# Rework of the first block's start-up: weight and column transposes, key batches before the loop, and the schedule of the remaining ones

A Trainium2 kernel in Tile, reviewed for correctness before it was run.

## The reference

~~~python
import numpy as np
import jax
import jax.numpy as jnp
def _softmax(x, axis=-1):
    return jax.nn.softmax(x, axis=axis)
def _gelu(x):
    return jax.nn.gelu(x, approximate=True)
def _silu(x):
    return jax.nn.silu(x)
def _sigmoid(x):
    return jax.nn.sigmoid(x)
def _layernorm(x, axis=-1, eps=1e-5):
    m = jnp.mean(x, axis=axis, keepdims=True)
    v = jnp.var(x, axis=axis, keepdims=True)
    return (x - m) / jnp.sqrt(v + eps)
def _scatter_add(tgt, idx, src, axis=0):
    return tgt.at[idx].add(src)
def _segment_sum(src, seg, n):
    return jax.ops.segment_sum(src, seg, n)
kernel_name = 'mk_conv_seq_d2_conv_nhwc96_6575f0'
def setup_inputs(seed: int = 0):
    np.random.seed(seed)
    _w = jnp.asarray
    def _rec_inputs():
        import jax
        import jax.numpy as jnp
        _gk = jax.random.key(seed)
        x = -0.0001732 + 1 * jax.random.normal(jax.random.fold_in(_gk, 1), (4, 128, 96, 96), jnp.float32)
        return x
    x = _rec_inputs()
    def _L0_conv_setup():
        import jax, jax.numpy as jnp
        import numpy as np
        B, C, CI, H, W = (4, 128, 64, 96, 96)
        SS = 2
        BN_EPS = 1e-05
        def conv1x1(x, w, b):
            return jnp.einsum('bchw,oc->bohw', x, w) + b[None, :, None, None]
        def maxpool2(x):
            b, c, h, w = x.shape
            return x.reshape(b, c, h // 2, 2, w // 2, 2).max(axis=(3, 5))
        key = jax.random.key(seed)
        ks = jax.random.split(key, 12)
        s_in = 1.0 / np.sqrt(C)
        s_ci = 1.0 / np.sqrt(CI)
        return {'x': jax.random.normal(ks[0], (B, C, H, W), jnp.float32), 'g_w': jax.random.normal(ks[1], (CI, C), jnp.float32) * s_in, 'g_b': jax.random.normal(ks[2], (CI,), jnp.float32) * 0.01, 'theta_w': jax.random.normal(ks[3], (CI, C), jnp.float32) * s_in, 'theta_b': jax.random.normal(ks[4], (CI,), jnp.float32) * 0.01, 'phi_w': jax.random.normal(ks[5], (CI, C), jnp.float32) * s_in, 'phi_b': jax.random.normal(ks[6], (CI,), jnp.float32) * 0.01, 'W_w': jax.random.normal(ks[7], (C, CI), jnp.float32) * s_ci, 'W_b': jax.random.normal(ks[8], (C,), jnp.float32) * 0.01, 'bn_gamma': jax.random.normal(ks[9], (C,), jnp.float32) * 0.1 + 1.0, 'bn_beta': jax.random.normal(ks[10], (C,), jnp.float32) * 0.1, 'bn_mean': jax.random.normal(ks[11], (C,), jnp.float32) * 0.1, 'bn_var': jax.random.uniform(jax.random.fold_in(key, 99), (C,), jnp.float32, 0.5, 1.5)}
    _L0_conv_all = _L0_conv_setup()
    _L0_conv_in = {k: v for k, v in _L0_conv_all.items() if k in ('g_w', 'g_b', 'theta_w', 'theta_b', 'phi_w', 'phi_b', 'W_w', 'W_b', 'bn_gamma', 'bn_beta', 'bn_mean', 'bn_var', )}
    del _L0_conv_all
    def _L1_conv_setup():
        import jax, jax.numpy as jnp
        import numpy as np
        B, C, CI, H, W = (4, 128, 64, 96, 96)
        SS = 2
        BN_EPS = 1e-05
        def conv1x1(x, w, b):
            return jnp.einsum('bchw,oc->bohw', x, w) + b[None, :, None, None]
        def maxpool2(x):
            b, c, h, w = x.shape
            return x.reshape(b, c, h // 2, 2, w // 2, 2).max(axis=(3, 5))
        key = jax.random.key(seed)
        ks = jax.random.split(key, 12)
        s_in = 1.0 / np.sqrt(C)
        s_ci = 1.0 / np.sqrt(CI)
        return {'x': jax.random.normal(ks[0], (B, C, H, W), jnp.float32), 'g_w': jax.random.normal(ks[1], (CI, C), jnp.float32) * s_in, 'g_b': jax.random.normal(ks[2], (CI,), jnp.float32) * 0.01, 'theta_w': jax.random.normal(ks[3], (CI, C), jnp.float32) * s_in, 'theta_b': jax.random.normal(ks[4], (CI,), jnp.float32) * 0.01, 'phi_w': jax.random.normal(ks[5], (CI, C), jnp.float32) * s_in, 'phi_b': jax.random.normal(ks[6], (CI,), jnp.float32) * 0.01, 'W_w': jax.random.normal(ks[7], (C, CI), jnp.float32) * s_ci, 'W_b': jax.random.normal(ks[8], (C,), jnp.float32) * 0.01, 'bn_gamma': jax.random.normal(ks[9], (C,), jnp.float32) * 0.1 + 1.0, 'bn_beta': jax.random.normal(ks[10], (C,), jnp.float32) * 0.1, 'bn_mean': jax.random.normal(ks[11], (C,), jnp.float32) * 0.1, 'bn_var': jax.random.uniform(jax.random.fold_in(key, 99), (C,), jnp.float32, 0.5, 1.5)}
    _L1_conv_all = _L1_conv_setup()
    _L1_conv_in = {k: v for k, v in _L1_conv_all.items() if k in ('g_w', 'g_b', 'theta_w', 'theta_b', 'phi_w', 'phi_b', 'W_w', 'W_b', 'bn_gamma', 'bn_beta', 'bn_mean', 'bn_var', )}
    del _L1_conv_all
    return {
        "x": x,
        "L0_conv_g_w": _L0_conv_in["g_w"],
        "L0_conv_g_b": _L0_conv_in["g_b"],
        "L0_conv_theta_w": _L0_conv_in["theta_w"],
        "L0_conv_theta_b": _L0_conv_in["theta_b"],
        "L0_conv_phi_w": _L0_conv_in["phi_w"],
        "L0_conv_phi_b": _L0_conv_in["phi_b"],
        "L0_conv_W_w": _L0_conv_in["W_w"],
        "L0_conv_W_b": _L0_conv_in["W_b"],
        "L0_conv_bn_gamma": _L0_conv_in["bn_gamma"],
        "L0_conv_bn_beta": _L0_conv_in["bn_beta"],
        "L0_conv_bn_mean": _L0_conv_in["bn_mean"],
        "L0_conv_bn_var": _L0_conv_in["bn_var"],
        "L1_conv_g_w": _L1_conv_in["g_w"],
        "L1_conv_g_b": _L1_conv_in["g_b"],
        "L1_conv_theta_w": _L1_conv_in["theta_w"],
        "L1_conv_theta_b": _L1_conv_in["theta_b"],
        "L1_conv_phi_w": _L1_conv_in["phi_w"],
        "L1_conv_phi_b": _L1_conv_in["phi_b"],
        "L1_conv_W_w": _L1_conv_in["W_w"],
        "L1_conv_W_b": _L1_conv_in["W_b"],
        "L1_conv_bn_gamma": _L1_conv_in["bn_gamma"],
        "L1_conv_bn_beta": _L1_conv_in["bn_beta"],
        "L1_conv_bn_mean": _L1_conv_in["bn_mean"],
        "L1_conv_bn_var": _L1_conv_in["bn_var"],
    }
def reference(x, L0_conv_g_w, L0_conv_g_b, L0_conv_theta_w, L0_conv_theta_b, L0_conv_phi_w, L0_conv_phi_b, L0_conv_W_w, L0_conv_W_b, L0_conv_bn_gamma, L0_conv_bn_beta, L0_conv_bn_mean, L0_conv_bn_var, L1_conv_g_w, L1_conv_g_b, L1_conv_theta_w, L1_conv_theta_b, L1_conv_phi_w, L1_conv_phi_b, L1_conv_W_w, L1_conv_W_b, L1_conv_bn_gamma, L1_conv_bn_beta, L1_conv_bn_mean, L1_conv_bn_var):
    import jax
    import jax.numpy as jnp
    def _L0_conv_ref(x, g_w, g_b, theta_w, theta_b, phi_w, phi_b, W_w, W_b, bn_gamma, bn_beta, bn_mean, bn_var):
        import jax, jax.numpy as jnp
        import numpy as np
        B, C, CI, H, W = (4, 128, 64, 96, 96)
        SS = 2
        BN_EPS = 1e-05
        def conv1x1(x, w, b):
            return jnp.einsum('bchw,oc->bohw', x, w) + b[None, :, None, None]
        def maxpool2(x):
            b, c, h, w = x.shape
            return x.reshape(b, c, h // 2, 2, w // 2, 2).max(axis=(3, 5))
        b = x.shape[0]
        g_x = maxpool2(conv1x1(x, g_w, g_b)).reshape(b, CI, -1).transpose(0, 2, 1)
        theta_x = conv1x1(x, theta_w, theta_b).reshape(b, CI, -1).transpose(0, 2, 1)
        phi_x = maxpool2(conv1x1(x, phi_w, phi_b)).reshape(b, CI, -1)
        f = jnp.einsum('bqc,bck->bqk', theta_x, phi_x)
        attn = jax.nn.softmax(f, axis=-1)
        y = jnp.einsum('bqk,bkc->bqc', attn, g_x)
        y = y.transpose(0, 2, 1).reshape(b, CI, H, W)
        W_y = conv1x1(y, W_w, W_b)
        inv = bn_gamma * jax.lax.rsqrt(bn_var + BN_EPS)
        W_y = W_y * inv[None, :, None, None] + (bn_beta - bn_mean * inv)[None, :, None, None]
        return W_y + x
    def _L1_conv_ref(x, g_w, g_b, theta_w, theta_b, phi_w, phi_b, W_w, W_b, bn_gamma, bn_beta, bn_mean, bn_var):
        import jax, jax.numpy as jnp
        import numpy as np
        B, C, CI, H, W = (4, 128, 64, 96, 96)
        SS = 2
        BN_EPS = 1e-05
        def conv1x1(x, w, b):
            return jnp.einsum('bchw,oc->bohw', x, w) + b[None, :, None, None]
        def maxpool2(x):
            b, c, h, w = x.shape
            return x.reshape(b, c, h // 2, 2, w // 2, 2).max(axis=(3, 5))
        b = x.shape[0]
        g_x = maxpool2(conv1x1(x, g_w, g_b)).reshape(b, CI, -1).transpose(0, 2, 1)
        theta_x = conv1x1(x, theta_w, theta_b).reshape(b, CI, -1).transpose(0, 2, 1)
        phi_x = maxpool2(conv1x1(x, phi_w, phi_b)).reshape(b, CI, -1)
        f = jnp.einsum('bqc,bck->bqk', theta_x, phi_x)
        attn = jax.nn.softmax(f, axis=-1)
        y = jnp.einsum('bqk,bkc->bqc', attn, g_x)
        y = y.transpose(0, 2, 1).reshape(b, CI, H, W)
        W_y = conv1x1(y, W_w, W_b)
        inv = bn_gamma * jax.lax.rsqrt(bn_var + BN_EPS)
        W_y = W_y * inv[None, :, None, None] + (bn_beta - bn_mean * inv)[None, :, None, None]
        return W_y + x
    def _gn(v, G=32, eps=1e-5):
        B_, H_, W_, C_ = v.shape
        g = v.reshape(B_, H_, W_, G, C_ // G)
        m = jnp.mean(g, axis=(1, 2, 4), keepdims=True)
        s = jnp.var(g, axis=(1, 2, 4), keepdims=True)
        return ((g - m) / jnp.sqrt(s + eps)).reshape(v.shape)
    def _ln_c(v, eps=1e-6):
        m = jnp.mean(v, axis=-1, keepdims=True)
        s = jnp.var(v, axis=-1, keepdims=True)
        return (v - m) / jnp.sqrt(s + eps)
    def _ln_t(v, eps=1e-5):
        m = jnp.mean(v, axis=-1, keepdims=True)
        s = jnp.var(v, axis=-1, keepdims=True)
        return (v - m) / jnp.sqrt(s + eps)
    def _to_tokens(v):
        B_, H_, W_, C_ = v.shape
        return v.reshape(B_, H_ * W_, C_)
    def _from_tokens(t, like):
        return t.reshape(like.shape)
    x = _L0_conv_ref(x, L0_conv_g_w, L0_conv_g_b, L0_conv_theta_w, L0_conv_theta_b, L0_conv_phi_w, L0_conv_phi_b, L0_conv_W_w, L0_conv_W_b, L0_conv_bn_gamma, L0_conv_bn_beta, L0_conv_bn_mean, L0_conv_bn_var)
    x = _L1_conv_ref(x, L1_conv_g_w, L1_conv_g_b, L1_conv_theta_w, L1_conv_theta_b, L1_conv_phi_w, L1_conv_phi_b, L1_conv_W_w, L1_conv_W_b, L1_conv_bn_gamma, L1_conv_bn_beta, L1_conv_bn_mean, L1_conv_bn_var)
    return x
~~~

## The kernel before

This version passed the check below.

Parts that the change does not touch are left out, as marked.

~~~python
from contextlib import ExitStack
import concourse.bass as bass
import concourse.tile as tile
from concourse import mybir
from concourse.bass import ts
from concourse.masks import make_identity
from concourse._compat import with_exitstack
F32 = mybir.dt.float32
I32 = mybir.dt.int32
AF = mybir.ActivationFunctionType
ALU = mybir.AluOpType
AX = mybir.AxisListType
PSUM = bass.MemoryType.PSUM
P = 128
B, C, CI, H, W = 4, 128, 64, 96, 96
HW = H * W
NK = (H // 2) * (W // 2)
QT = 512
NQ = HW // QT
KT = 128
NKT = NK // KT
GT = 6
CC = 4 * W
MC = 384
NMC = NK // MC
BN_EPS = 1e-5
PARAMS = ["g_w", "g_b", "theta_w", "theta_b", "phi_w", "phi_b", "W_w", "W_b",
          "bn_gamma", "bn_beta", "bn_mean", "bn_var"]
PT = 2 * QT
NP = HW // PT
KB = 2
NB = NKT // KB
FIRST = 6
NU = 4
UB = 3
UN = 4 * W
UK = UN // 4
TB = NKT // 2
STEPS = (8, 9, 11, 12, 14, 17, 20, 23)
THETAS = 6
ALONE = (1, 10)
LOADS = (4, 12)
STORE = 3
DRAIN = 15
FOLDS = (8, 9, 11, 12, 15), (17, 18, 20, 21, 24)
HALVES = (11, 1)
SOON = 8
NORM, PROJECT = (1, 11), (3, 13)
PREPARE = (1, 4, 10)
SQ = 32
EXPS = 5
WARM = (5, 3)
CYCLE = 2 * NB
ORDER = ((0, 0), (1, 0), (0, 1), (2, 0), (1, 1), (3, 0), (2, 1), (3, 1))
SHIFT = 35.0
SUM_MIN, SUM_MAX = 1e-20, 1e30
@with_exitstack
def shifted_blocks(ctx: ExitStack, tc: tile.TileContext, x: bass.AP, layers, out: bass.AP, flag):
    nc = tc.nc
    const = ctx.enter_context(tc.tile_pool(name="const", bufs=1))
    prep = ctx.enter_context(tc.tile_pool(name="prep", bufs=1))
    xp = ctx.enter_context(tc.tile_pool(name="xp", bufs=3))
    kvp = ctx.enter_context(tc.tile_pool(name="kvp", bufs=2))
    work = ctx.enter_context(tc.tile_pool(name="work", bufs=2))
    rowp = ctx.enter_context(
        tc.tile_pool(name="rowp", bufs=2, space=bass.MemoryType.DRAM)
    )
    ps_sc = ctx.enter_context(tc.tile_pool(name="ps_sc", bufs=2, space=PSUM))
    ps_av = ctx.enter_context(tc.tile_pool(name="ps_av", bufs=1, space=PSUM))
    ps_misc = ctx.enter_context(tc.tile_pool(name="ps_misc", bufs=2, space=PSUM))
# ... lines 71 to 73 left out
    kept = const.tile([P, UN], F32, name="kept")
    ident, first_rows, late_rows = (kept[:, ts(i, P)] for i in range(3))
    make_identity(nc, ident)
    eps = const.tile([P, 1], F32, name="eps")
    nc.vector.memset(eps, BN_EPS)
    nshift = const.tile([P, 1], F32, name="nshift")
    nc.vector.memset(nshift, -SHIFT)
    ones = const.tile([P, CI], F32, name="ones")
    nc.vector.memset(ones, 1.0)
    notes = const.tile([P, len(ORDER) * NP + 1, 2], F32, name="notes")
    nc.vector.memset(notes, 0.0)
    stage = const.tile([P, NK], F32, name="stage")
    pooled = const.tile([P, 2, UB * UK], F32, name="pooled")
    sums = [const.tile([P, 2, UN], F32, name=f"sums_{i}") for i in range(2)]
    parts = const.tile([P, SQ], F32, name="parts")
    nc.vector.memset(parts, 1.0)
    limits = const.tile([P, 2], F32, name="limits")
    for i, limit in enumerate((SUM_MAX, 1.0 / SUM_MIN)):
        nc.vector.memset(limits[:, i : i + 1], limit)
    def new_x(b):
        return xp.tile([C, HW], F32, tag="x", name=f"x_{b}")
# ... lines 95 to 104 left out
    def transposed(src, rows, cols, name, ps=None):
        if ps is None:
            ps = ps_misc.tile([P, QT], F32, tag="misc", name=f"{name}_ps")
        nc.tensor.transpose(ps[:cols, :rows], src, ident[:rows, :rows])
        t = const.tile([cols, rows], F32, name=name)
        nc.vector.tensor_copy(t, ps[:cols, :rows])
        return t
    def turned(dst, src):
        squares = [(i, j) for i in range(src.shape[0] // SQ) for j in range(src.shape[1] // SQ)]
        def step(some):
            for i, j in some:
                nc.vector.transpose(dst[ts(j, SQ), ts(i, SQ)], src[ts(i, SQ), ts(j, SQ)])
        return [lambda n=n: step(squares[n : n + 4]) for n in range(0, len(squares), 4)]
    class Layer:
        def __init__(self, l, p):
            self.l, self.p, self.col = l, p, {}
        def load_gphi(self, engines):
            self.gphi_nat = prep.tile([2 * CI, C], F32, tag="gphi_nat", name=f"gphi_nat_{self.l}")
            for i, key in enumerate(("g", "phi")):
                engines[i].dma_start(out=self.gphi_nat[ts(i, CI), :], in_=self.p[f"{key}_w"])
        def load_theta(self, engine):
            self.theta_nat = prep.tile([CI, C], F32, tag="theta_nat", name=f"theta_nat_{self.l}")
            engine.dma_start(out=self.theta_nat, in_=self.p["theta_w"])
        def load_W(self, engine):
            self.W_nat = prep.tile([C, CI], F32, tag="W_nat", name=f"W_nat_{self.l}")
            engine.dma_start(out=self.W_nat, in_=self.p["W_w"])
            self.g_b = prep.tile([C, CI], F32, tag="g_b", name=f"g_b_{self.l}")
            engine.dma_start(out=self.g_b, in_=self.p["g_b"].partition_broadcast(C))
        def make_std(self):
            self.std = prep.tile([C, 1], F32, name=f"std_{self.l}")
            nc.scalar.activation(self.std, self.col["bn_var"], AF.Sqrt, bias=eps)
        def make_gphi(self):
            self.gphi = transposed(self.gphi_nat, 2 * CI, C, f"gphiT_{self.l}")
        def make_theta(self, ps=None):
            self.theta = transposed(self.theta_nat, CI, C, f"thetaT_{self.l}", ps=ps)
        def make_scale(self):
# ... lines 141 to 143 left out
        def steps_gphi(self):
            self.gphi = const.tile([C, 2 * CI], F32, name=f"gphiT_{self.l}")
            return turned(self.gphi, self.gphi_nat)
        def steps_mixed(self):
            low, high = slice(0, CI), slice(CI, P)
            g, phi = slice(0, CI), slice(CI, 2 * CI)
            m = self.mixed = const.tile([P, 7, CI], F32, name=f"mixed_{self.l}")
# ... lines 151 to 175 left out
        def steps_theta(self):
            self.theta = const.tile([C, CI], F32, name=f"thetaT_{self.l}")
            return turned(self.theta, self.theta_nat)
        def steps_W(self):
            self.W = const.tile([2 * CI, C], F32, name=f"WT_{self.l}")
            self.W_bn = prep.tile([C, CI], F32, tag="W_bn", name=f"W_bn_{self.l}")
            self.inv = prep.tile([C, 1], F32, name=f"inv_{self.l}")
            twice = lambda: nc.scalar.copy(self.W[CI:, :], self.W[:CI, :])
            return [self.make_scale] + turned(self.W[:CI, :], self.W_bn) + [twice, self.make_shift]
        def make_shift(self):
            nc.vector.tensor_mul(self.g_b, self.g_b, self.W_bn)
            through = prep.tile([C, 1], F32, name=f"through_{self.l}")
            nc.vector.tensor_reduce(through, self.g_b, AX.X, ALU.add)
            shift = const.tile([C, 1], F32, name=f"shift_{self.l}")
# ... lines 190 to 195 left out
    def columns(wanted, name, engine, rows=None):
        if rows is None:
            rows = prep.tile([SQ, C], F32, name=f"rows_{name}")
        nc.vector.memset(rows, 0.0)
        for i, (w, key) in enumerate(wanted):
            n = w.p[key].shape[0]
            for h in range(C // n):
                engine.dma_start(out=rows[i : i + 1, ts(h, n)], in_=as_row(w.p[key]))
        def make(ps=None):
            if ps is None:
                cols = const.tile([C, SQ], F32, name=f"cols_{name}")
                for step in turned(cols, rows):
                    step()
            else:
                cols = transposed(rows[: len(wanted), :], len(wanted), C, f"cols_{name}", ps=ps)
            for i, (w, key) in enumerate(wanted):
                w.col[key] = cols[:, i : i + 1]
        return make
    def two_banks(name):
        return [ps_misc.tile([P, QT], F32, tag="misc", name=f"{name}_{i}") for i in range(2)]
    def crosswise(part, take):
        def half(step):
            for c in range(2):
                for i in range(2):
                    out, lhsT, rhs = part(i, ts(i ^ step, CI), c)
                    nc.tensor.matmul(out, lhsT=lhsT, rhs=rhs, start=step == 0, stop=step == 1)
        return (lambda: half(0)), (lambda: half(1)), take
    class Block:
        def __init__(self, xt, w, store, name):
            self.xt, self.w, self.store, self.name = xt, w, store, name
            self.whole, self.gphi = False, stage
        def begin_keys(self):
            name = self.name
            self.phi = kvp.tile([P, NK], F32, tag="phi", name=f"phi_{name}")
            self.gT = kvp.tile([P, NKT, CI], F32, tag="gT", name=f"gT_{name}")
            self.centre = kvp.tile([P, 1], F32, tag="centre", name=f"centre_{name}")
            if not self.whole:
                self.thetas = rowp.tile([P, HW // 2], F32, tag="thetas", name=f"thetas_{name}")
        def keys_of(self, k, c, h):
            if self.whole:
                return self.phi[ts(h, CI), ts(2 * k + c, CI)]
            plane = h if k < TB else 1 - h
            return self.planes()[ts(h, CI), plane, ts(2 * (k % TB) + c, CI)]
        def planes(self):
            return self.phi.rearrange("p (i n) -> p i n", i=2)
        def chunk(self, k, rows):
            first, height, left, width = ((0, 8, 0, 64), (8, 8, 0, 64), (0, 16, 64, 32))[k % 3]
            first += k // 3 * 16
            pixels = self.xt[rows, :].rearrange("p (h w) -> p h w", w=W)
            return pixels[:, first : first + height, left : left + width]
        def pool(self, k, ps):
            w = self.chunk(k, slice(0, CI)).shape[2] // 2
            nc.vector.tensor_reduce(
                self.gphi[:, ts(k, KT)].rearrange("p (h w) -> p h w", w=w),
                ps.rearrange("p (h a w b) -> p h w a b", a=2, b=2, w=w),
                AX.XY,
                ALU.max,
            )
        def products(self, k, ps, upper=True, lower=True):
            pixels = self.chunk(k, slice(0, P))
            n = pixels.shape[1] // 2
            some = slice(0 if upper else n, 2 * n if lower else n)
            cols = slice(0 if upper else QT // 2, QT if lower else QT // 2)
            for c in range(2):
                nc.tensor.matmul(
                    ps[ts(c, CI), cols], lhsT=self.w.gphi[:, ts(c, CI)],
                    rhs=pixels[:, some, :], start=True, stop=True,
                )
        def banks(self, j):
            if j % 2 == 0:
                return two_banks(f"gphi_ps_{self.name}_{j}")
            ps = ps_sc.tile([P, PT], F32, tag="sc", name=f"gphi_ps_{self.name}_{j}")
            return [ps[:, ts(i, QT)] for i in range(2)]
        def pooled(self, j):
            pss = self.banks(j)
            for step in (self.products, self.pool):
                for i in range(2):
                    step(j * KB + i, pss[i])
        def pooled_first(self, between):
            pss = self.banks(0) + self.banks(1)
            self.products(0, pss[0])
            self.products(2, pss[2], lower=False)
            between()
            self.pool(0, pss[0])
            self.products(1, pss[1])
            self.pool(1, pss[1])
            self.products(2, pss[2], upper=False)
            self.products(3, pss[3])
            return pss[2:]
        def chunks(self, j):
            pss = two_banks(f"gphi_ps_{self.name}_{j}")
            def part(i, rows, c):
                return (
                    pss[i][ts(c, CI), :], self.w.gphi[rows, ts(c, CI)],
                    self.chunk(j * KB + i, rows),
                )
            def take():
                for i in range(2):
                    self.pool(j * KB + i, pss[i])
            return crosswise(part, take)
        def singly(self, j):
            pss = two_banks(f"gphi_ps_{self.name}_{j}")
            products = [lambda i=i: self.products(j * KB + i, pss[i]) for i in range(2)]
            pools = [lambda i=i: self.pool(j * KB + i, pss[i]) for i in range(2)]
            return products[0], pools[0], products[1], pools[1]
        def centring(self, n):
            centre, gphi = self.centre, self.gphi
            nc.vector.tensor_reduce(centre[CI:, :], gphi[CI:, : n * KT], AX.X, ALU.add)
            nc.vector.tensor_scalar(
                centre[CI:, :], centre[CI:, :], -1.0 / (n * KT), None, ALU.mult
            )
        def centred(self, keys):
            nc.scalar.activation(
                self.phi[CI:, keys], self.gphi[CI:, keys], AF.Identity, bias=self.centre[CI:, :]
            )
        def copied(self, keys):
            nc.scalar.copy(self.phi[:CI, keys], self.phi[CI:, keys])
        def batch(self, j):
            self.centred(ts(j, KB * KT))
            self.copied(ts(j, KB * KT))
        def square(self, i, k):
            tiles = ts(i, GT)
            g = self.gphi[:CI, :].rearrange("p (t k) -> p t k", k=KT)
            for c in range(CI // 32):
                nc.vector.transpose(
                    self.gT[ts(k, 32), tiles, ts(c, 32)], g[ts(c, 32), tiles, ts(k, 32)]
                )
    class Unit:
        def __init__(self, blk, u):
# ... lines 325 to 327 left out
            self.steps = (
                (self.shared, self.shared_sum), (self.second, self.second_sum),
                (self.third, self.third_sum), (self.fourth, self.fourth_sum),
                (self.fifth, self.fifth_sum), (self.sixth, self.sixth_sum),
# ... lines 332 to 335 left out
        def pixels(self, j, rows, u=None):
            halves = self.blk.xt[rows, :].rearrange("p (c n) -> p c n", c=2)
            return halves[:, :, ts(UB * (self.u if u is None else u) + j, UN)]
        def build(self):
            low, high = slice(0, CI), slice(CI, P)
            one, two = sums
            def load(dst, src):
                return lambda: nc.sync.dma_start(out=dst(), in_=src())
            def add(dst, src):
                return lambda: nc.gpsimd.dma_start(out=dst(), in_=src(), accum_op=ALU.add)
            def x(j, rows):
                return lambda: self.pixels(j, rows)
            def of(tile, rows):
                return lambda: tile[rows]
            following = load(of(two, low), lambda: self.pixels(0, high, self.u + 1))
            return [
                (2, load(of(two, high), x(0, low))),
# ... lines 353 to 367 left out
        def both(self, *some):
            self.pss = two_banks(f"unit_ps_{self.name}")
            self.A, self.B = (ps[:, :UN] for ps in self.pss)
            for c in range(2):
# ... lines 372 to 382 left out
        def shared_sum(self):
            nc.scalar.copy(self.s[:, 5, :], self.B)
            nc.scalar.copy(kept, self.A)
        def second(self):
            low, high = slice(0, CI), slice(CI, P)
            self.both(
# ... lines 389 to 399 left out
        def third_sum(self):
            first = self.s[:, 5, :] if self.opens else kept
            nc.vector.tensor_add(self.s[:, 5, :], first, self.A)
            nc.vector.tensor_sub(self.s[:, 2, :], self.s[:, 1, :], self.B)
            nc.vector.tensor_add(self.s[:, 3, :], self.s[:, 3, :], self.s[:, 2, :])
# ... lines 405 to 459 left out
        def put_theta(self, j, i):
            nc.sync.dma_start(out=self.blk.thetas[:, self.columns(j)], in_=self.s[:, i, :])
        def pool(self, side, j, i):
            nc.vector.tensor_reduce(
                pooled[:, side, ts(j, UK)].rearrange("p (h w) -> p h w", w=W // 2),
# ... lines 465 to 467 left out
            )
        def pools(self):
            return [
                (11, lambda: self.pool(0, 0, 5)), (13, lambda: self.pool(1, 0, 3)),
# ... lines 472 to 481 left out
        def spread(self):
# ... lines 483 to 488 left out
            for h in range(2):
                nc.scalar.copy(dst[ts(1 - h, CI), 1], dst[ts(h, CI), 0])
        def square(self, side):
            src = pooled[ts(side, CI), 0, :].rearrange("p (b k) -> p b k", k=32)
            for c in range(CI // 32):
# ... lines 494 to 496 left out
    class Pair:
# ... lines 498 to 512 left out
        def load_theta(self):
            self.th = work.tile([P, QT], F32, tag="theta", name=f"theta_{self.name}", bufs=3)
            nc.sync.dma_start(out=self.th, in_=self.blk.thetas[:, ts(self.p, QT)])
        def theta_alone(self):
            pss = two_banks(f"theta_ps_{self.name}")
            def make():
                for c in range(2):
                    for r in range(2):
# ... lines 521 to 524 left out
                        )
            def take():
                self.take_theta(pss[0])
                nc.vector.tensor_add(self.th, self.th, pss[1])
            return make, take
        def take_theta(self, ps):
            self.th = work.tile([P, QT], F32, tag="theta", name=f"theta_{self.name}", bufs=3)
            nc.scalar.activation(self.th, ps, AF.Identity, bias=self.blk.w.col["theta_b"])
        def scores(self, k):
            ps = ps_sc.tile([P, PT], F32, tag="sc", name=f"sc_{self.name}_{k}")
# ... lines 535 to 540 left out
            e = work.tile([P, PT], F32, tag="exp", name=f"exp_{self.name}_{k}", bufs=EXPS)
            nc.scalar.activation(e, ps, AF.Exp, bias=nshift)
            self.es[k] = e
        def add_up(self, k):
            e = self.es[k]
            if k == 1:
                self.sum = work.tile([P, PT], F32, tag="sum", name=f"sum_{self.name}")
# ... lines 548 to 550 left out
        def values(self, k):
            if k == 0:
                self.av = ps_av.tile([P, PT], F32, tag="av", name=f"av_{self.name}")
# ... lines 554 to 561 left out
            if k == NKT - 1 and not self.last:
                self.halves = work.tile([P, PT], F32, tag="halves", name=f"halves_{self.name}")
                nc.scalar.copy(self.halves, self.av)
        def last_denominators(self):
# ... lines 566 to 568 left out
            den = ps_sc.tile([P, PT], F32, tag="sc", name="den_last_ps")[:, :n]
# ... lines 570 to 590 left out
        def folds(self):
# ... lines 592 to 594 left out
            def cross():
                self.turned = work.tile(
# ... lines 597 to 617 left out
            def turn():
# ... lines 619 to 623 left out
                both = work.tile([P, 2, SQ], F32, tag="both", name=f"both_{self.name}", bufs=1)
# ... lines 625 to 628 left out
                row = rowp.tile([2, QT], F32, tag="row", name=f"row_{self.name}")
# ... lines 630 to 642 left out
        def turn(self, h):
            if h == 0:
                self.turned = work.tile(
# ... lines 646 to 652 left out
        def invert(self):
            four = late_rows[:SQ, :].rearrange("p (k q) -> p k q", q=SQ)
            both = work.tile([P, 2, SQ], F32, tag="both", name=f"both_{self.name}", bufs=1)[:SQ]
# ... lines 656 to 672 left out
        def add_halves(self):
            self.y = self.halves[:, :QT]
            if self.number < late:
                nc.gpsimd.dma_start(out=self.y, in_=self.halves[:, QT:], accum_op=ALU.add)
            else:
                nc.vector.tensor_add(self.y, self.y, self.halves[:, QT:])
        def normalise(self):
            nc.vector.tensor_mul(self.y, self.y, self.rc)
        def multiply(self):
            self.pss = two_banks(f"W_ps_{self.name}")
            for c in range(2):
                for h in range(2):
# ... lines 685 to 688 left out
        def add(self):
            here = self.runs(self.blk.xt)
            if self.number < late:
# ... lines 692 to 699 left out
                )
            else:
                for h in range(2):
                    dst = here[:, h, :]
# ... lines 704 to 707 left out
        def put(self):
            if self.blk.store is not None:
                nc.sync.dma_start(out=self.runs(self.blk.store), in_=self.runs(self.blk.xt))
        def finish(self, check, result):
            n = QT // 2
            good = check()
            y = work.tile([P, PT], F32, tag="halves", name=f"halves_{self.name}")
            for i in range(2):
                rows = [slice(r, r + 1) for r in range(2)] if i == 0 else [slice(0, 2)]
                for r in rows:
                    here = [t.rearrange("p (r n) -> p r n", r=2)[:, r, ts(i, n)] for t in (y, self.av)]
                    rc = self.rc[:, ts(i, n)].unsqueeze(1).to_broadcast([P, r.stop - r.start, n])
                    nc.vector.tensor_mul(*here, rc)
            last = ps_sc.tile([P, PT], F32, tag="sc", name=f"W_ps_{self.name}")
            both = last.rearrange("p (r n) -> p r n", r=2)[:, :, :n]
            pss = [two_banks(f"W_ps_{self.name}"), [last[:, ts(h, QT)] for h in range(2)]]
            for i in range(2):
                for r in range(2):
# ... lines 726 to 746 left out
    def thetas(both):
        pss = two_banks(f"theta_ps_{both[0].name}")
        def part(i, rows, c):
            pair = both[i]
# ... lines 751 to 753 left out
            )
        def take():
            for i in range(2):
                both[i].take_theta(pss[i])
        return crosswise(part, take)
    ws = [Layer(l, p) for l, p in enumerate(layers)]
    ws[0].load_gphi((nc.scalar, nc.sync))
    xs = {0: load_x(0, 12)}
    ws[0].load_theta(nc.scalar)
    first_cols = columns(
        [(ws[0], "theta_b"), (ws[0], "bn_var"), (ws[1], "bn_var")], "first", nc.scalar,
        first_rows[:SQ, :],
    )
    nc.scalar.preload_act_table(AF.Sqrt)
    rest = ("bn_gamma", "bn_beta", "bn_mean", "W_b")
    other_cols = columns(
        [(w, key) for w in ws for key in rest] + [(ws[1], "theta_b")], "other", nc.sync
    )
    ws[0].load_W(nc.sync)
    blocks = []
    for b, l in ORDER:
        store = out[b].rearrange("c h w -> c (h w)") if l else None
        blocks.append(Block(None, ws[l], store, f"{b}_{l}"))
    def set_x(n):
        blocks[n].xt = xs[ORDER[n][0]]
    def begin(n):
        blocks[n].begin_keys()
    pairs = [Pair(blk, p, n * NP + p) for n, blk in enumerate(blocks) for p in range(NP)]
    total = len(pairs) * NB
    warm = ps_av.tile([P, PT], F32, tag="av", name="warm_ps")
    def busy(n):
        for i in range(n):
            nc.tensor.matmul(warm[:, :P], lhsT=ident, rhs=ident, start=True, stop=True)
    set_x(0)
    blocks[0].whole = True
    begin(0)
    b0 = blocks[0]
    busy(WARM[0])
    ws[0].make_gphi()
    busy(WARM[1])
    second_batch = b0.pooled_first(lambda: ws[0].make_theta(warm[:, QT:]))
    b0.centring(KB)
    b0.batch(0)
    for j in range(1, FIRST):
        if j == 1:
            for i in range(KB):
                b0.pool(KB + i, second_batch[i])
            first_cols(warm[:, :QT])
        else:
            b0.pooled(j)
        if j == 3:
            th = ps_sc.tile([P, PT], F32, tag="sc", name="theta_ps_0")[:, :QT]
            pairs[0].theta(th)
            pairs[0].take_theta(th)
        if j < FIRST - 1:
            b0.batch(j)
        if j == 1:
            for w in ws:
                w.make_std()
            nc.scalar.preload_act_table(AF.Exp)
    for k in range(KT // 32):
        b0.square(0, k)
    xs[1] = load_x(1)
    after = {8: [other_cols]}
    for i, step in enumerate(ws[0].steps_mixed()):
        after[3 + i] = after.get(3 + i, []) + [step]
    for i, step in enumerate(ws[0].steps_W()):
        after[(10, 11, 12, 13, 17)[i]] = [step]
    after[9] = [lambda: ws[1].load_gphi((nc.sync, nc.sync)), lambda: ws[1].load_theta(nc.sync)]
    after[17] += [lambda: ws[1].load_W(nc.sync)]
    steps = [lambda i=i: late_steps("gphi", i) for i in range(4)]
    steps += [lambda i=i: late_steps("theta", i) for i in range(2)]
    steps += [lambda i=i: late_steps("mixed", i) for i in range(5)]
    steps += [lambda i=i: late_steps("W", i) for i in range(5)]
    made = {}
    def late_steps(what, i):
        if i == 0:
            made[what] = getattr(ws[1], f"steps_{what}")()
        made[what][i]()
    for i, step in enumerate(steps):
        after[CYCLE + i // len(PREPARE) * CYCLE + PREPARE[i % len(PREPARE)]] = [step]
    keys = {2 * j: (0, FIRST + j) for j in range(NB - FIRST)}
    squares = {k: [(1, k)] for k in range(4)} | {5: [(2, k) for k in range(4)]}
    stages, tails = {}, {}
    def later(t, step):
        tails.setdefault(t, []).append(step)
    for n in range(1, len(blocks)):
        first = (n - 1) * NP * NB // CYCLE * CYCLE
        later(first, lambda n=n: set_x(n))
        later(first + STEPS[3], lambda n=n: begin(n))
        for u in range(NU):
            unit, cycle = Unit(blocks[n], u), first + u * CYCLE
            for i, t in enumerate(STEPS):
                if i == 0 and not unit.opens:
                    continue
                assert cycle + t not in stages
                stages[cycle + t] = (unit, i)
            for i, step in unit.build() + unit.pools():
                later(cycle + i, step)
    loads = {
        2 * CYCLE + 7 + i // 2 * CYCLE + i % 2 * 7: (2, i) for i in range(6)
    } | {
        14 * CYCLE + 14 + (i + 1) // 2 * CYCLE - i % 2 * 7: (3, i) for i in range(6)
    }
    late = len(pairs) - 2
    ends = {
        total - 3: (NKT - 8,), total - 2: (NKT - 7,), total - 1: (NKT - 6, NKT - 5),
        total: range(NKT - 4, NKT),
    }
    gone, pending = [], (None, None)
    for t in range(total + 1):
        q, s = 2 * (t // CYCLE), t % CYCLE
        even, odd = pairs[q : q + 2] if t < total else (None, None)
        first, second, take = None, *pending
        pending = (None, None)
        if t == 1:
            first, second = second, None
        unit, stage_of = stages.get(t, (None, None))
        assert unit is None or (t not in keys and second is None)
        if t in keys:
            n, i = keys[t]
            if t == 0:
                first, take, *pending = blocks[n].singly(i)
            else:
                first, *pending = blocks[n].chunks(i)
        elif unit:
            first, take = unit.steps[stage_of]
        elif t == THETAS:
            first, *pending = thetas(pairs[1:3])
        elif 0 < q < NP - 1 and s in ALONE:
            second, take = pairs[q + 1 + ALONE.index(s)].theta_alone()
        elif t == total - 1:
            second, take = even.multiply, even.add
        elif gone and s in PROJECT:
            pair = gone[PROJECT.index(s)]
            second, take = pair.multiply, pair.add
            later(t + STORE, pair.put)
        if t < total:
            now, j = divmod(t, NB)
            if s == 0 and q:
                gone = pairs[q - 2 : q]
            if s == 0 and q < late:
                for pair, at in zip((even, odd), FOLDS):
                    for i, step in zip(at, pair.folds()):
                        later(t + i, step)
            for i, at in enumerate(LOADS):
                if s == at and NP - 1 <= q < len(pairs) - 1 - i:
                    pairs[q + 1 + i].load_theta()
            if q == late and s == DRAIN:
                nc.gpsimd.drain()
            if t in loads:
# ... lines 905 to 907 left out
                load_part(b, xs[b], i, 6)
        for i in range(KB):
            if t < total:
                pairs[now].scores(j * KB + i)
            if i == 0 and first:
                first()
        if second:
            second()
        if t == 1:
            take()
            take = None
        for i in range(KB):
            if t < total:
                pairs[now].add_up(j * KB + i)
            if i == 0 and take:
                take()
        if t == 0:
            b0.batch(FIRST - 1)
        if t - 1 in keys and t < NB:
            b0.batch(keys[t - 1][1])
        if t:
            before, j = divmod(t - 1, NB)
            for k in ends.get(t, range(j * KB, (j + 1) * KB)):
                pairs[before].values(k)
        if t < total:
            for i, pair in enumerate(gone):
                if s == NORM[i]:
                    pair.normalise()
            for i, pair in enumerate((even, gone[1] if gone else None)):
                if pair is None:
                    continue
                sooner = q == late and i == 0
                if sooner and s in (SOON, SOON + 1):
                    pair.turn(s - SOON)
                if s == (SOON + 2 if sooner else HALVES[i]):
                    pair.add_halves()
                if sooner and s == SOON + 2:
                    pair.invert()
            if q == late and s == 15:
                even.normalise()
        if t == total - 1:
            odd.last_denominators()
        for i, k in squares.get(t, []):
            b0.square(i, k)
        for step in tails.pop(t, []):
            step()
        for step in after.pop(t, []):
            step()
    assert not after and not tails
    good = const.tile([P, 2], F32, name="good")
    def check():
        ps = ps_sc.tile([P, PT], F32, tag="sc", name="good_ps")[:1, :1]
# ... lines 960 to 970 left out
def general_blocks(ctx: ExitStack, tc: tile.TileContext, x: bass.AP, layers, out: bass.AP):
    nc = tc.nc
    const = ctx.enter_context(tc.tile_pool(name="const", bufs=1))
    prep = ctx.enter_context(tc.tile_pool(name="prep", bufs=2))
    xp = ctx.enter_context(tc.tile_pool(name="xp", bufs=2))
    yp = ctx.enter_context(tc.tile_pool(name="yp", bufs=1))
    kvp = ctx.enter_context(tc.tile_pool(name="kvp", bufs=2))
    work = ctx.enter_context(tc.tile_pool(name="work", bufs=3))
    ps_max = ctx.enter_context(tc.tile_pool(name="ps_max", bufs=3, space=PSUM))
    ps_sc = ctx.enter_context(tc.tile_pool(name="ps_sc", bufs=2, space=PSUM))
    ps_av = ctx.enter_context(tc.tile_pool(name="ps_av", bufs=2, space=PSUM))
    ps_misc = ctx.enter_context(tc.tile_pool(name="ps_misc", bufs=1, space=PSUM))
    ident = const.tile([P, P], F32, name="ident")
    make_identity(nc, ident)
    eps = const.tile([P, 1], F32, name="eps")
    nc.vector.memset(eps, BN_EPS)
    def load_x(b):
        xt = xp.tile([C, HW], F32, tag="x", name=f"x_{b}")
# ... lines 989 to 995 left out
    def column(src, name):
        t = const.tile([src.shape[0], 1], F32, name=name)
        nc.gpsimd.dma_start(out=t, in_=as_column(src))
        return t
    def transposed(src, rows, cols, name):
        ps = ps_misc.tile([P, QT], F32, tag="misc", name=f"{name}_ps")
        nc.tensor.transpose(ps[:cols, :rows], src, ident[:rows, :rows])
        t = const.tile([cols, rows], F32, name=name)
        nc.vector.tensor_copy(t, ps[:cols, :rows])
        return t
    def load_layer(l, p):
        w = {}
        for name, pair in (("theta", ("theta", "theta")), ("gphi", ("g", "phi"))):
            nat = prep.tile([2 * CI, C], F32, tag="wnat", name=f"{name}_nat_{l}")
            bias = const.tile([2 * CI, 1], F32, name=f"{name}_b_{l}")
# ... lines 1011 to 1020 left out
        std = const.tile([C, 1], F32, name=f"std_{l}")
        nc.scalar.activation(std, var, AF.Sqrt, bias=eps)
        inv = const.tile([C, 1], F32, name=f"inv_{l}")
        nc.vector.reciprocal(inv, std)
        nc.vector.tensor_mul(inv, inv, gamma)
        shift = const.tile([C, 1], F32, name=f"shift_{l}")
# ... lines 1027 to 1029 left out
        W_nat = prep.tile([C, CI], F32, tag="Wnat", name=f"W_nat_{l}")
        nc.gpsimd.dma_start(out=W_nat, in_=p["W_w"])
        W_bn = prep.tile([C, CI], F32, tag="Wbn", name=f"W_bn_{l}")
# ... lines 1033 to 1035 left out
    def keys_and_values(xt, w, name):
        gphi = kvp.tile([P, NK], F32, tag="gphi", name=f"gphi_{name}")
        phi1 = kvp.tile([CI + 1, NK], F32, tag="phi1", name=f"phi1_{name}")
        gT = kvp.tile([P, NKT, 2 * CI], F32, tag="gT", name=f"gT_{name}")
        nc.gpsimd.memset(phi1[CI:, :], 1.0)
        nc.gpsimd.memset(gT[:, :, CI:], 1.0)
        def pooled(r):
            ps = ps_sc.tile([P, QT], F32, tag="sc", name=f"gphi_ps_{name}_{r}")
# ... lines 1044 to 1046 left out
            full = work.tile([P, CC], F32, tag="full", name=f"full_{name}_{r}")
            nc.scalar.activation(full, ps[:, :CC], AF.Identity, bias=w["gphi_b"])
            half = work.tile([P, CC // 2], F32, tag="half", name=f"half_{name}_{r}")
# ... lines 1050 to 1057 left out
        def spread(i):
            keys = ts(i, GT * KT)
            nc.scalar.copy(phi1[:CI, keys], gphi[CI:, keys])
            ps = ps_max.tile([P, QT], F32, tag="mx", name=f"gT_ps_{name}_{i}")
# ... lines 1062 to 1076 left out
    def stage1(xt, w, phis, name):
        th = work.tile([P, QT], F32, tag="theta", name=f"theta_{name}")
        mx = work.tile([P, QT // P, NMC], F32, tag="mxs", name=f"mx_{name}")
        nm = work.tile([P, QT // P], F32, tag="nm", name=f"nm_{name}")
        def theta():
            ps = ps_misc.tile([P, QT], F32, tag="misc", name=f"theta_ps_{name}")
            nc.tensor.matmul(ps, lhsT=w["theta"], rhs=xt, start=True, stop=True)
            nc.scalar.activation(th, ps, AF.Identity, bias=w["theta_b"])
        def pair(a, c):
            pss = []
            for h in range(2):
                ps = ps_max.tile([P, QT], F32, tag="mx", name=f"max_ps_{name}_{a}_{c + h}")
# ... lines 1089 to 1102 left out
        def row():
            ps = ps_misc.tile([P, QT], F32, tag="misc", name=f"m_ps_{name}")
# ... lines 1105 to 1116 left out
    def finish(av, xt, w, dst, store, name):
        rc = work.tile([CI, QT], F32, tag="rc", name=f"rc_{name}")
        y = work.tile([CI, QT], F32, tag="y", name=f"y_{name}")
# ... lines 1120 to 1123 left out
        def project():
            ps = ps_misc.tile([P, QT], F32, tag="misc", name=f"W_ps_{name}")
# ... lines 1126 to 1138 left out
    def stage2(th, phi1, gT, hooks, name):
        av = ps_av.tile([P, QT], F32, tag="av", name=f"av_{name}")
        es = {}
        def scores(k):
            ps = ps_sc.tile([P, QT], F32, tag="sc", name=f"sc_{name}_{k}")
# ... lines 1144 to 1146 left out
            e = work.tile([P, QT], F32, tag="exp", name=f"exp_{name}_{k}", bufs=4)
# ... lines 1148 to 1160 left out
    def block(xt, w, yt, store, name):
# ... lines 1162 to 1166 left out
        for i in range(NQ):
# ... lines 1168 to 1176 left out
            else:
                dst = work.tile([C, QT], F32, tag="out", name=f"out_{tag}")
# ... lines 1179 to 1184 left out
    for b in range(B):
        nxt = load_x(b + 1) if b + 1 < B else None
        yt = yp.tile([C, HW], F32, tag="y1", name=f"y1_{b}")
# ... lines 1188 to 1190 left out
def nonlocal_blocks(tc: tile.TileContext, x: bass.AP, layers, out: bass.AP):
    with tc.tile_pool(name="flag", bufs=1) as pool:
        flag = pool.tile([1, 1], I32, name="flag")
# ... lines 1194 to 1197 left out
_INS = ["x"] + [f"L{l}_conv_{p}" for l in range(2) for p in PARAMS]
_OUTS = [((B, C, H, W), "float32")]
def kernel(**inputs):
# ... lines 1201 to 1207 left out
    for name in _INS:
        a = _np.ascontiguousarray(inputs[name])
        arrays[f"in_{name}_dram"] = a
        args[name] = nc.dram_tensor(f"in_{name}_dram", a.shape, _mybir.dt.from_np(a.dtype), kind="ExternalInput").ap()
    outs = []
    for i, (shape, dtype) in enumerate(_OUTS):
        dt = _mybir.dt.from_np(_np.dtype(dtype))
        outs.append(nc.dram_tensor(f"out_{i}_dram", shape, dt, kind="ExternalOutput").ap())
# ... lines 1216 to 1222 left out
~~~

## The change

The start-up of block 0 takes its theta weight and its first parameter columns off TensorE and out of the warm-up PSUM tile. They are turned with 32×32 VectorE transposes, and the columns pass through an idle third of `kept`. Seven of the nine key batches are now pooled before the main loop, and the four squares of the first group of value tiles are spread over those trips. The last two batches use the crosswise `chunks` form at steps 1 and 4, so the special `singly` case and its handling at steps 0 and 1 go away.

~~~diff
--- before.py
+++ after.py
@@ -29,9 +29,9 @@
 PT = 2 * QT
 NP = HW // PT
 KB = 2
 NB = NKT // KB
-FIRST = 6
+FIRST = 7
 NU = 4
 UB = 3
 UN = 4 * W
 UK = UN // 4
@@ -200,15 +200,14 @@
         for i, (w, key) in enumerate(wanted):
             n = w.p[key].shape[0]
             for h in range(C // n):
                 engine.dma_start(out=rows[i : i + 1, ts(h, n)], in_=as_row(w.p[key]))
-        def make(ps=None):
-            if ps is None:
-                cols = const.tile([C, SQ], F32, name=f"cols_{name}")
-                for step in turned(cols, rows):
-                    step()
-            else:
-                cols = transposed(rows[: len(wanted), :], len(wanted), C, f"cols_{name}", ps=ps)
+        def make(between=None):
+            cols = const.tile([C, SQ if between is None else len(wanted)], F32, name=f"cols_{name}")
+            for step in turned(cols if between is None else between, rows):
+                step()
+            if between is not None:
+                nc.vector.tensor_copy(cols, between[:, : len(wanted)])
             for i, (w, key) in enumerate(wanted):
                 w.col[key] = cols[:, i : i + 1]
         return make
     def two_banks(name):
@@ -270,13 +269,12 @@
             pss = self.banks(j)
             for step in (self.products, self.pool):
                 for i in range(2):
                     step(j * KB + i, pss[i])
-        def pooled_first(self, between):
+        def pooled_first(self):
             pss = self.banks(0) + self.banks(1)
             self.products(0, pss[0])
             self.products(2, pss[2], lower=False)
-            between()
             self.pool(0, pss[0])
             self.products(1, pss[1])
             self.pool(1, pss[1])
             self.products(2, pss[2], upper=False)
@@ -292,13 +290,8 @@
             def take():
                 for i in range(2):
                     self.pool(j * KB + i, pss[i])
             return crosswise(part, take)
-        def singly(self, j):
-            pss = two_banks(f"gphi_ps_{self.name}_{j}")
-            products = [lambda i=i: self.products(j * KB + i, pss[i]) for i in range(2)]
-            pools = [lambda i=i: self.pool(j * KB + i, pss[i]) for i in range(2)]
-            return products[0], pools[0], products[1], pools[1]
         def centring(self, n):
             centre, gphi = self.centre, self.gphi
             nc.vector.tensor_reduce(centre[CI:, :], gphi[CI:, : n * KT], AX.X, ALU.add)
             nc.vector.tensor_scalar(
@@ -790,30 +783,32 @@
     b0 = blocks[0]
     busy(WARM[0])
     ws[0].make_gphi()
     busy(WARM[1])
-    second_batch = b0.pooled_first(lambda: ws[0].make_theta(warm[:, QT:]))
+    for step in ws[0].steps_theta():
+        step()
+    first_cols(late_rows[:, :SQ])
+    second_batch = b0.pooled_first()
     b0.centring(KB)
     b0.batch(0)
     for j in range(1, FIRST):
         if j == 1:
             for i in range(KB):
                 b0.pool(KB + i, second_batch[i])
-            first_cols(warm[:, :QT])
         else:
             b0.pooled(j)
         if j == 3:
             th = ps_sc.tile([P, PT], F32, tag="sc", name="theta_ps_0")[:, :QT]
             pairs[0].theta(th)
             pairs[0].take_theta(th)
+        if j >= GT // KB:
+            b0.square(0, j - GT // KB)
         if j < FIRST - 1:
             b0.batch(j)
         if j == 1:
             for w in ws:
                 w.make_std()
             nc.scalar.preload_act_table(AF.Exp)
-    for k in range(KT // 32):
-        b0.square(0, k)
     xs[1] = load_x(1)
     after = {8: [other_cols]}
     for i, step in enumerate(ws[0].steps_mixed()):
         after[3 + i] = after.get(3 + i, []) + [step]
@@ -831,9 +826,9 @@
             made[what] = getattr(ws[1], f"steps_{what}")()
         made[what][i]()
     for i, step in enumerate(steps):
         after[CYCLE + i // len(PREPARE) * CYCLE + PREPARE[i % len(PREPARE)]] = [step]
-    keys = {2 * j: (0, FIRST + j) for j in range(NB - FIRST)}
+    keys = {1 + 3 * j: (0, FIRST + j) for j in range(NB - FIRST)}
     squares = {k: [(1, k)] for k in range(4)} | {5: [(2, k) for k in range(4)]}
     stages, tails = {}, {}
     def later(t, step):
         tails.setdefault(t, []).append(step)
@@ -865,18 +860,13 @@
         q, s = 2 * (t // CYCLE), t % CYCLE
         even, odd = pairs[q : q + 2] if t < total else (None, None)
         first, second, take = None, *pending
         pending = (None, None)
-        if t == 1:
-            first, second = second, None
         unit, stage_of = stages.get(t, (None, None))
         assert unit is None or (t not in keys and second is None)
         if t in keys:
             n, i = keys[t]
-            if t == 0:
-                first, take, *pending = blocks[n].singly(i)
-            else:
-                first, *pending = blocks[n].chunks(i)
+            first, *pending = blocks[n].chunks(i)
         elif unit:
             first, take = unit.steps[stage_of]
         elif t == THETAS:
             first, *pending = thetas(pairs[1:3])
@@ -912,20 +902,17 @@
             if i == 0 and first:
                 first()
         if second:
             second()
-        if t == 1:
-            take()
-            take = None
         for i in range(KB):
             if t < total:
                 pairs[now].add_up(j * KB + i)
             if i == 0 and take:
                 take()
-        if t == 0:
+        if t == 1:
             b0.batch(FIRST - 1)
-        if t - 1 in keys and t < NB:
-            b0.batch(keys[t - 1][1])
+        if t - 2 in keys:
+            b0.batch(keys[t - 2][1])
         if t:
             before, j = divmod(t - 1, NB)
             for k in ends.get(t, range(j * KB, (j + 1) * KB)):
                 pairs[before].values(k)
~~~

## The check

The check is the build for the chip, then a run in the instruction-level simulator with its race detector on. The run must end, and the outputs must be finite and agree with the reference within bounds. The ways it can end:

A. it passes
B. a data race: two accesses to the same memory (SBUF, PSUM or DRAM) that nothing orders, a PSUM bank conflict among them
C. a semaphore race: a wait that different increments can meet, or an increment or clear that is not ordered with a wait and can change what the wait sees
D. deadlock or hang: instructions wait on each other for ever, whether the build finds the cycle, the simulator stops, or the run times out
E. NaN or inf turns up in an output or on the way
F. wrong values: finite, but they differ from the reference by more than the check allows
G. a read of memory that was never written or still holds another tile's data, or an access out of bounds
H. the build refuses the kernel: no space, an operand or instruction that the hardware rules do not allow, or a check of the builder such as low-precision accumulation
I. the chip stops the program with an error

## The review, before the run

**Key batches, riskiest first.** NKT = 18 and KB = 2 give nine batches, 0 to 8. With `FIRST = 7`, pooling covers 0 and 1 through `pooled_first` and `second_batch`, then 2 to 6 through `pooled(j)`. `keys = {1 + 3 * j: ...}` gives {1: batch 7, 4: batch 8}. `chunks` runs its first half and the pending half one step apart, so batch 7 is pooled at t=2 and batch 8 at t=5.

Centring: `batch(0)`; 1 to 5 under `if j < FIRST - 1`; 6 at `t == 1`; 7 at t=3; 8 at t=6, the last two from `t - 2 in keys`. `scores` of pair 0 needs batch j at t=j. The tight cases are 6 (written t=1), 7 (t=3) and 8 (t=6, read t=8). Each batch is traced once, after its pool and before its reader. `stage` is next used by block 1, whose unit stages start at t=8 or later, after the last read at t=6.

**Value tiles.** `square(0, j - GT // KB)` runs for j = 3 to 6, so k = 0 to 3, all four. It reads tiles 0 to 5, which are batches 0 to 2 and already pooled. `values(0)` is at t=1. `square(1, k)` at t=0 to 3 reads batches 3 to 5, and `values(6)` is at t=4. `square(2, k)` at t=5 stands after `take()` of the same step, which pools chunks 16 and 17; `values(12)` is at t=7. Safe.

**Control variables.** At t=0 nothing is pending. At t=1 `first, *pending = blocks[n].chunks(i)` unpacks three callables, with no inherited `second` or `take`. Pending work lands at t=2 and t=5. `THETAS` at 6 fills 7, and unit stages begin no earlier than 8, so the assert holds. Neither `singly` nor the `between` argument of `pooled_first` has a caller left in the code shown.

**PSUM.** The pools need 4 + 2 + 2 = 8 banks, unchanged. The two `misc` slots go to `pooled(6)`, then chunks at 1–2, 4–5, and thetas at 6–7; each pair is drained by its `pool` or `take` before the next. The crosswise groups put c=0 and c=1 in different partition halves of a bank. The Trainium skill's PSUM page says accumulation-bit clearing is per bank and quadrant, so those open groups do not disturb each other.

`warm` is now only written, by `busy`. Its slot passes to the first `av` tile, also written by TensorE. No reader remains to wait for, and nothing reads its unwritten columns.

**`first_cols` scratch.** `kept` is 384 wide, so `late_rows[:, :SQ]` is columns 256 to 287, disjoint from `ident` (0 to 127) and `first_rows` (128 to 255). `turned` on [32,128] makes four squares writing `dst[ts(j, SQ), ts(0, SQ)]`, so all 128×32 is filled before `tensor_copy(cols, between[:, : len(wanted)])`. Source rows beyond the three loaded ones are zeroed by `nc.vector.memset(rows, 0.0)`. The Trainium skill's VectorE page warns that same-engine read-after-write still needs a semaphore; Tile supplies it for these tracked accesses. `nc.scalar.copy(kept, self.A)` belongs to the later units, and the columns live in `cols` by then.

**Theta.** `steps_theta` writes [128,64] from [64,128] in eight squares, two steps, the same shape and layout as the old PE result. It precedes `pairs[0].theta(th)` at j=3. Moving 32×32 blocks is exact. The same `turned` helper already serves layer 1, so the operand form was already accepted.

**Space and numerics.** `cols_first` stays [128,3] and `thetaT_0` stays [128,64], so SBUF does not grow. The centre still comes from the first 256 keys. `make_std` follows the column copy and precedes the Exp table preload.

**Deadlock.** VectorE now waits for the theta and column loads before the first pool. Those DMAs depend on no VectorE work but earlier memsets, so no cycle forms.

The least trust goes to the `late_rows` scratch inside the shared `kept` tile, because three kinds of data share it; the ranges and order above close it.

A 93%, B 1%, C 0.5%, D 1.5%, E 0.5%, F 1.5%, G 1%, H 1%, I 0%.

Forecast: A

## The result

The version passed the check. It also gave the right result on a Trainium2 chip.

## An earlier try

An earlier version of this change failed with a data race:

~~~text
PsumBankConflict: PSUM bank conflict (core 0): PE WRITE(gphi_ps_0_0_6_0_268) and the earlier PE WRITE(gphi_ps_0_0_6_0_268) both use PSUM bank 7, partitions 0-31, and nothing orders them: the earlier instruction is PE instruction #42 and engine PE is only synchronized with PE instructions through #33. PSUM collision: two Tensor Engine matmuls from different row tiles (stationary operands at SBUF partitions 0 and 64, tiling mode 64x64) write the same PSUM bank quadrant (partitions 0-63 and 0-63) without ordering. The PE array runs different row tiles of one tiling mode concurrently; on trn2 this is NRT error 1004 (PSUM_COLLISION) at 4 or more fp32 columns per matmul and silently wrong sums at 1-2 columns. Order the two with a semaphore wait, or put them on different banks. (neuron-cc's scheduler fences such pairs, in a pass concourse does not run; Tile serializes the accesses to each PSUM bank.)
[cut]
~~~

From that version to this one:

~~~diff
--- before.py
+++ after.py
@@ -24,19 +24,19 @@
 MC = 384
 NMC = NK // MC
 BN_EPS = 1e-5
 PARAMS = ["g_w", "g_b", "theta_w", "theta_b", "phi_w", "phi_b", "W_w", "W_b",
           "bn_gamma", "bn_beta", "bn_mean", "bn_var"]
 PT = 2 * QT
 NP = HW // PT
 KB = 2
 NB = NKT // KB
-FIRST = 6
+FIRST = 7
 NU = 4
 UB = 3
 UN = 4 * W
 UK = UN // 4
 TB = NKT // 2
 STEPS = (8, 9, 11, 12, 14, 17, 20, 23)
 THETAS = 6
 ALONE = (1, 10)
 LOADS = (4, 12)
@@ -794,26 +794,26 @@
         if j == 1:
             for i in range(KB):
                 b0.pool(KB + i, second_batch[i])
         else:
             b0.pooled(j)
         if j == 3:
             th = ps_sc.tile([P, PT], F32, tag="sc", name="theta_ps_0")[:, :QT]
             pairs[0].theta(th)
             pairs[0].take_theta(th)
+        if j >= GT // KB:
+            b0.square(0, j - GT // KB)
         if j < FIRST - 1:
             b0.batch(j)
         if j == 1:
             for w in ws:
                 w.make_std()
             nc.scalar.preload_act_table(AF.Exp)
-    for k in range(KT // 32):
-        b0.square(0, k)
     xs[1] = load_x(1)
     after = {8: [other_cols]}
     for i, step in enumerate(ws[0].steps_mixed()):
         after[3 + i] = after.get(3 + i, []) + [step]
     for i, step in enumerate(ws[0].steps_W()):
         after[(10, 11, 12, 13, 17)[i]] = [step]
     after[9] = [lambda: ws[1].load_gphi((nc.sync, nc.sync)), lambda: ws[1].load_theta(nc.sync)]
     after[17] += [lambda: ws[1].load_W(nc.sync)]
     steps = [lambda i=i: late_steps("gphi", i) for i in range(4)]
@@ -821,19 +821,19 @@
     steps += [lambda i=i: late_steps("mixed", i) for i in range(5)]
     steps += [lambda i=i: late_steps("W", i) for i in range(5)]
     made = {}
     def late_steps(what, i):
         if i == 0:
             made[what] = getattr(ws[1], f"steps_{what}")()
         made[what][i]()
     for i, step in enumerate(steps):
         after[CYCLE + i // len(PREPARE) * CYCLE + PREPARE[i % len(PREPARE)]] = [step]
-    keys = {2 * j: (0, FIRST + j) for j in range(NB - FIRST)}
+    keys = {1 + 3 * j: (0, FIRST + j) for j in range(NB - FIRST)}
     squares = {k: [(1, k)] for k in range(4)} | {5: [(2, k) for k in range(4)]}
     stages, tails = {}, {}
     def later(t, step):
         tails.setdefault(t, []).append(step)
     for n in range(1, len(blocks)):
         first = (n - 1) * NP * NB // CYCLE * CYCLE
         later(first, lambda n=n: set_x(n))
         later(first + STEPS[3], lambda n=n: begin(n))
         for u in range(NU):
@@ -859,23 +859,19 @@
     for t in range(total + 1):
         q, s = 2 * (t // CYCLE), t % CYCLE
         even, odd = pairs[q : q + 2] if t < total else (None, None)
         first, second, take = None, *pending
         pending = (None, None)
         unit, stage_of = stages.get(t, (None, None))
         assert unit is None or (t not in keys and second is None)
         if t in keys:
             n, i = keys[t]
-            if t == 0:
-                *steps, take = blocks[n].chunks(i)
-                first = lambda: [step() for step in steps]
-            else:
-                first, *pending = blocks[n].chunks(i)
+            first, *pending = blocks[n].chunks(i)
         elif unit:
             first, take = unit.steps[stage_of]
         elif t == THETAS:
             first, *pending = thetas(pairs[1:3])
         elif 0 < q < NP - 1 and s in ALONE:
             second, take = pairs[q + 1 + ALONE.index(s)].theta_alone()
         elif t == total - 1:
             second, take = even.multiply, even.add
         elif gone and s in PROJECT:
@@ -906,22 +902,22 @@
             if i == 0 and first:
                 first()
         if second:
             second()
         for i in range(KB):
             if t < total:
                 pairs[now].add_up(j * KB + i)
             if i == 0 and take:
                 take()
-        if t == 0:
+        if t == 1:
             b0.batch(FIRST - 1)
-        if t - 1 in keys and t < NB:
-            b0.batch(keys[t - 1][1])
+        if t - 2 in keys:
+            b0.batch(keys[t - 2][1])
         if t:
             before, j = divmod(t - 1, NB)
             for k in ends.get(t, range(j * KB, (j + 1) * KB)):
                 pairs[before].values(k)
         if t < total:
             for i, pair in enumerate(gone):
                 if s == NORM[i]:
                     pair.normalise()
             for i, pair in enumerate((even, gone[1] if gone else None)):
~~~

## Which parts matter

Each of these was run through the same check:

- the change without its part at lines 33 to 210 (from `FIRST = 6`) of the kernel before: was refused by the build ("AssertionError: assertion failed: out_space == MemoryType::PSUM /   line 1182, in nonlocal_blocks: shifted_blocks(tc, x, layers, out, flag) /   line 790, in shifted_blocks: first_cols(late_rows[:, :SQ])")

## Why

**The two halves of a key batch on PSUM.** This is the place the earlier try decides. `crosswise` writes each output twice: `half(0)` with the stationary rows `ts(i ^ 0, CI)`, then `half(1)` with `ts(i ^ 1, CI)`. For bank `pss[0]` and c=0 that means stationary rows 0–63 first, then rows 64–127, both into partitions 0–63. These are different row tiles on one bank and quadrant. The Trainium skill's PSUM page says software must order two such writes.

Within one half there is no clash: i=0 and i=1 use different banks, and c=0 and c=1 use different partitions. Only the pair across halves needs an order.

The earlier try had `FIRST = 6` and ran batch 6 at t=0 with `first = lambda: [step() for step in steps]`. That put `half(1)` directly behind `half(0)`, with no score between them. The detector named `gphi_ps_0_0_6_0`, which is block 0_0, j=6, i=0, with stationary operands at partitions 0 and 64. It said PE was synchronised only through #33 while the earlier write was #42.

This version removes that spot. Batch 6 now goes through `pooled(j)`, whose `products` contract all 128 rows in one matmul, so there is no second row tile. Batches 7 and 8 use `chunks` through `first, *pending = blocks[n].chunks(i)`, as they did in the earlier try; that form moves `half(1)` to the next step.

Counted in code order for batch 7: t=1 issues `scores(2)`, `half(0)`, `scores(3)`; t=2 issues `scores(4)`, `scores(5)`, `half(1)`. `ps_sc` has two slots, so `scores(5)` reuses the slot of `scores(3)` and must wait for its Exp. That Exp waits for matmuls issued after `half(0)`, so PE has a wait past the first half before the second begins. `scores(4)` alone would not do, because `scores(2)` precedes `half(0)`. Batch 8 repeats this with `scores(9)` and `scores(11)` at t=4 and t=5. Calling `second()` before the scores of its step would lose this wait (not run).

**Keys before their scores.** Batch 6 is centred at t=1 and read at t=6, batch 7 at t=3 and t=7, batch 8 at t=6 and t=8. With `FIRST = 6` and the new `keys`, batch 8 would be scheduled to start at t=7 and be centred at t=9, after its scores at t=8; its pending half at t=8 would also trip the loop's `assert` if block 1's first unit has a stage there (not run).

**Columns through `late_rows`.** `make` turns `rows` into `between` with VectorE transposes, then copies into `cols`. The scratch is columns 256–287 of `kept`, apart from `ident` and `first_rows`. The part-removal run kept the old `make`, which sent `late_rows[:, :SQ]` into `nc.tensor.transpose`; the build refused it because the output was not PSUM. The new call and the new `make` therefore belong together.

**Value tiles.** `square(0, 0)` first runs at j=3, when batches 0 to 2, its tiles 0 to 5, are pooled.

**Not settled.** The earlier try's diff changes `FIRST`, `keys`, the squares and the batch times together, so no run separates them. The part-removal run stopped in the build and says nothing about `FIRST` alone. The wait chain above is read from code order and slot counts; the clean detector run covers the order actually built.

## On a chip

This version also gave the right result on a Trainium2 chip, so the pass did not leave that open here. In general, a PSUM collision needs two accesses to overlap in time, so the safety rests on the ordering that the detector checks more than on one good run; the earlier try's message gives error 1004 at 4 or more fp32 columns per matmul and silently wrong sums at 1–2.

## The review in hindsight

The forecast was right. It rested on the schedule count and the scratch order: batches 7 and 8 at t=1 and t=4, pending halves at t=2 and t=5, each centred before its scores, and all 128×32 of the scratch written before the copy.

There is a real gap in the PSUM paragraph. It cleared the crosswise groups with "accumulation-bit clearing is per bank and quadrant, so those open groups do not disturb each other". That concerns c=0 against c=1. It never asked what orders `half(0)` against `half(1)`, which write the same bank and partitions from stationary rows 0–63 and 64–127. That was the fault of the earlier try.

The code shows the question in `ts(i ^ step, CI)`, and the answer in the distance between `first()` and `second()` with the two `ps_sc` slots. The review noted the halves "one step apart" but used it only for the pool times.

Calling batch 6 a tight case was also loose: it is centred at t=1 and read at t=6.

## What to carry to other kernels

When a contraction is split into row halves that accumulate in one PSUM bank, find the wait that separates the two matmuls; different row tiles can collide there even on one engine. Recheck this whenever a schedule change moves the halves closer together, since the order may come only from other work between them. Check accumulation bits and row-tile collisions as two separate questions. When a scratch buffer that TensorE writes moves from PSUM to SBUF, change the instruction that writes it in the same edit, because a TensorE transpose into SBUF is refused.
